# A change to a kernel

A Trainium2 kernel in raw Bass. Each change is traced through the code before it is run; then its result is given, and at the end why.

## The inputs

From the reference program:

~~~python
kernel_name = 'mk_adj_preln_d4_adj_128_38d3dd'
~~~

The reference program's inputs, by name, type and shape:

~~~text
x: float32 [64, 256, 128]
adj: float32 [256, 256]
L0_gnn_b_lin: float32 [256]
L0_gnn_a: float32 [256]
L1_gnn_Wi: float32 [128, 128]
L1_gnn_bi: float32 [128]
L1_gnn_We: float32 [256, 1]
L1_gnn_be: float32 [1]
L1_gnn_Wn: float32 [256, 128]
L1_gnn_bn: float32 [128]
L1_gnn_Wm: float32 [256, 128]
L1_gnn_bm: float32 [128]
L2_gnn_q: float32 [128, 128]
L2_gnn_k: float32 [128, 128]
L2_gnn_v: float32 [128, 128]
L3_gnn_w3_w: float32 [128, 256]
L3_gnn_w3_b: float32 [128]
L3_gnn_u3_w: float32 [128, 128]
L3_gnn_u3_b: float32 [128]
L3_gnn_w4_w: float32 [128, 256]
L3_gnn_w4_b: float32 [128]
L3_gnn_w5_w: float32 [128, 256]
L3_gnn_w5_b: float32 [128]
L3_gnn_u5_w: float32 [128, 128]
L3_gnn_u5_b: float32 [128]
~~~

## The kernel

This version passes the check below. Parts that the changes do not touch are left out, as marked.

~~~python
from contextlib import ExitStack
import concourse.bass as bass
from concourse import mybir
F32 = mybir.dt.float32
ALU = mybir.AluOpType
ACT = mybir.ActivationFunctionType
AXIS = mybir.AxisListType
P = 128
N = 256
NB = N // P
E = 256
EC = E // P
NEG_SLOPE0 = 0.2
MASK_ALPHA1 = 0.005
LN_EPS = 1e-5
STEPS = 5
LOGIT_BOUND2 = 8.0
GROUPS = 4
ROWS = P // GROUPS
LOTS_B = EC * ROWS
LOTS = 2 * LOTS_B
RING = 12
BLOCKS = GROUPS * NB
SIDES = 2
SIDE_BLOCKS = BLOCKS // SIDES
SIGNED = 3
SUMMED_EVERY, SUMMED_AT = 4, 1
SUMMED_ROWS = [row for row in range(ROWS) if row % SUMMED_EVERY == SUMMED_AT]
SUMMED_NODES = N // ROWS * len(SUMMED_ROWS)
FIRST_ROW = (30, 28)
SIGNED_FROM, SIGNED_TO = 5, 2
FIRST_SUMS = 1
LEAD = 3
POST = (dict(score=5, exp=6, transpose=11, copy=12, aggregate=15, tanh=17, residual=18),
        dict(score=5, exp=6, transpose=14, copy=16, aggregate=22, tanh=24, residual=25))
PRE = (dict(stats=36, factors=38, norm=40, transpose=45, copy=47, project=56, evacuate=59),
       dict(stats=31, factors=33, norm=35, transpose=39, copy=42, project=47, evacuate=50))
LN1 = dict(stats=20, factors=22, norm=23, transpose=28, copy=29)
L1 = dict(shift=24, project=32, exp=34, elu=35, edge_terms=40, edge_copy=42, source=43, tanh=44, mask=46, halves=47, aggregate=49, agg_copy=52, receive=56, recv_exp=58, recv_elu=59, out=61, residual=63)
LN2 = dict(stats=64, factors=66, norm=68, transpose=70, copy=72)
L2 = dict(project=78, copy=81, scores=86, tanh=89, exp=90, mask=93, aggregate=103, residual=106)
LN3 = dict(stats=107, factors=109, norm=111, transpose=115, copy=118)
L3_FROM, L3_PERIOD, L3_FIRST_MESSAGE, L3_FIRST_CANDIDATE = 118, 25, 115, 2
L3 = dict(message=0, copy=3, gates=5, reset=9, update=11, candidate=13, z_gate=15, tanh=16, state=19, transpose=21, out=22, back=23)
def layer3_lot(s, stage):
    return (L3_FROM + s * L3_PERIOD + L3[stage]) % LOTS
LOADS0, LOADS_REST = 3, 22
SETUP_REST = dict(vector_raw=12, transpose=14, vector_turned=20, product=24, vector_product=30, ready=34)
DVE_CONST_A_WIDE, DVE_CONST_ALL = 5, 9
DVE_REST_TURNED, DVE_REST_ALL = 6, 7
VECTOR_BLOCK, VECTOR_START, SCALAR_BLOCK, POOL_BLOCK, POOL_START, VECTOR_SUMMED, POOL_SIGNED = 2.67, 0.69, 3.57, 4.75, 0.1, 3.92, 5.43
AHEAD = 3
LARGEST = 3.4028234e38
VECTOR, POOL, SCALAR = range(3)
def group_half(n):
    return divmod(n, NB)
class Plan:
    def __init__(self, turn):
        self.turn, self.has_sums = turn, turn >= FIRST_SUMS
        self.entries = [self.side_entries(side) for side in range(SIDES)]
        self.lots_half = len(self.entries[0])
        self.without = [LOTS_B * (n + 1) // (LOTS_B - self.lots_half) - 1 for n in range(LOTS_B - self.lots_half)]
        self.lot_number = [sum(self.has_lot(n) for n in range(t)) for t in range(LOTS + 1)]
        self.lots_turn = self.lot_number[LOTS]
        self.sum_lots = [t for t in range(LOTS) if self.sum_blocks(t)]
        self.shares = self.share_blocks()
        self.spare = self.spare_blocks()
        self.pieces = [self.vector_pieces(t) for t in range(LOTS)]
    def side_entries(self, side):
        rows = [(FIRST_ROW[side] + n) % ROWS for n in range(ROWS)]
        summed = SUMMED_ROWS if self.has_sums else []
        return [(row, c, row in summed) for row in rows for c in range(EC) if not (row in summed and c)]
    def has_lot(self, t):
        return t % LOTS_B not in self.without
    def entry(self, t, n):
        return self.entries[n // SIDE_BLOCKS][self.lot_number[t] % self.lots_half]
    def last_lot(self, y):
        return max(t for t in range(y * LOTS_B, (y + 1) * LOTS_B) if self.has_lot(t))
    def sum_blocks(self, t):
        return [n for n in range(BLOCKS) if self.has_lot(t) and self.entry(t, n)[2]]
    def signed_blocks(self, t):
        made = []
        for order, k in enumerate(self.sum_lots):
            for place, n in enumerate(self.sum_blocks(k)):
                at = max(k - SIGNED_FROM + place * (SIGNED_FROM - SIGNED_TO) // (SIDE_BLOCKS - 1), k - k % LOTS_B)
                if at == t:
                    made.append((order, k, n, place))
        return made
    def stage_costs(self):
        vector, scalar, pool = [0.0] * LOTS, [0.0] * LOTS, [0.0] * LOTS
        def put(costs, table, at, **stages):
            for name, cost in stages.items():
                book(costs, at + table[name], cost)
        def book(costs, t, cost):
            costs[t % LOTS] += cost / 2
            costs[(t - AHEAD) % LOTS] += cost / 2
        for h in range(2):
            half = h * LOTS_B
            if self.turn or h:
                put(vector, POST[h], half, score=7, transpose=1.5, residual=3.4)
                put(scalar, POST[h], half, exp=8, copy=3, tanh=5)
            put(vector, PRE[h], half, stats=7.0)
            put(scalar, PRE[h], half, norm=7.7, copy=2.7, evacuate=32)
            put(pool, PRE[h], half, factors=12)
            if self.has_sums:
                book(pool, half, 11)
        if self.turn:
            for ln in (LN1, LN2, LN3):
                put(vector, ln, 0, stats=12.5)
                put(scalar, ln, 0, norm=15.4, copy=4.8)
                put(pool, ln, 0, factors=12)
            put(pool, L1, 0, shift=13, halves=13)
            put(vector, L1, 0, elu=10, source=8, mask=12, agg_copy=6, recv_elu=10, residual=6)
            put(scalar, L1, 0, exp=5.7, edge_copy=4.8, tanh=14.2, agg_copy=4.8, recv_exp=5.7)
            put(vector, L2, 0, mask=11.4, residual=11.8)
            put(scalar, L2, 0, copy=9.6, tanh=9.6, exp=9.5)
        for s in range(STEPS):
            for costs, stages in ((vector, dict(update=7, state=18, out=6 if s == STEPS - 1 else 0)),
                                  (scalar, dict(copy=4.8, reset=5.7, z_gate=5.7, tanh=5.7, back=4.8 if s < STEPS - 1 else 0))):
                for stage, cost in stages.items():
                    lot = layer3_lot(s, stage)
                    if self.turn >= (1 if lot >= L3_FIRST_MESSAGE else 2):
                        book(costs, lot, cost)
        return vector, scalar, pool
    def share_blocks(self):
        vector, scalar, pool = self.stage_costs()
        shares, v, s, q = [], 0.0, 0.0, 0.0
        for t in range(LOTS):
            sums = self.sum_blocks(t)
            plain = [n for n in range(BLOCKS) if n not in sums]
            def costs(share):
                d, g, a = share
                return (v + (VECTOR_START * (1 + d % 2) + d * VECTOR_BLOCK if d else 0.0), q + (POOL_START + g * POOL_BLOCK if g else 0.0), s + a * SCALAR_BLOCK)
            q += POOL_SIGNED * len(self.signed_blocks(t))
            if self.has_lot(t):
                v += len(sums) * VECTOR_SUMMED
                d, g, a = share = min(((d, len(plain) - d - a, a) for d in range(0 if sums else NB, len(plain), NB) for a in range(1, len(plain) + 1 - d)),
                                      key=lambda share: sorted(costs(share), reverse=True))
# ... lines 139 to 146 left out
    def spare_blocks(self):
        spare = [0] * LOTS
        for h in range(2):
            for at in (POST[h]["transpose"], PRE[h]["stats"], PRE[h]["stats"]):
                spare[h * LOTS_B + at] += 1
        for ln in (LN1, LN2, LN3):
            spare[ln["stats"]] += 2
        for at in (L1["elu"], L1["recv_elu"], L2["residual"]):
            spare[at] += 1
        for s in range(STEPS):
            spare[layer3_lot(s, "state")] += 2
        return spare
    def vector_pieces(self, t):
        sums = self.sum_blocks(t)
        plain = [n for n in self.shares[t][VECTOR] if n not in sums]
        pieces = []
        for side in range(SIDES):
            of_side = [n for n in plain if n // SIDE_BLOCKS == side]
            even = len(of_side) - len(of_side) % 2
            if even:
                pieces.append((of_side[0], of_side[0] + even))
            pieces += [(n, n + 1) for n in of_side[even:]]
        pieces += [(n, n + 1) for n in sums]
        held = []
        for _ in range(self.spare[t]):
            if len(pieces) > 1:
                held.insert(0, pieces.pop())
            elif pieces and pieces[0][1] - pieces[0][0] > 1:
                first, end = pieces.pop()
                middle = end - 2 if end - first > 2 else end - 1
                pieces.append((first, middle))
                held.insert(0, (middle, end))
        return pieces + held, len(pieces)
    def node(self, t, n):
        g, half = group_half(n)
        return half * P + g * ROWS + self.entry(t, n)[0]
    def signed_node(self, t, n):
        g, half = group_half(n)
        return (half * GROUPS + g) * len(SUMMED_ROWS) + SUMMED_ROWS.index(self.entry(t, n)[0])
PLANS = [Plan(turn) for turn in range(3)]
def plan_of(m):
    return PLANS[min(m, 2)]
def gnn_stack(nc, x, adj, L0_b, L0_a, L1_Wi, L1_bi, L1_We, L1_be, L1_Wn, L1_bn, L1_Wm, L1_bm, L2_q, L2_k, L2_v,
              L3_w3_w, L3_w3_b, L3_u3_w, L3_u3_b, L3_w4_w, L3_w4_b, L3_w5_w, L3_w5_b, L3_u5_w, L3_u5_b, out):
    BATCHES = x.shape[0]
    PAIRS = BATCHES // 2
    PLACE, ROUND, MADE = {}, {}, {}
    counts, number = {}, 0
    for m in range(PAIRS):
        plan = plan_of(m)
        for t in range(LOTS):
            if plan.has_lot(t):
# ... lines 199 to 206 left out
    class Turn:
        def __init__(self, m):
            self.m = m
            self.has_main = m < PAIRS
            self.has_post = [1 <= m <= PAIRS, self.has_main]
            self.has_l12 = 1 <= m <= PAIRS
            self.has_l3 = m >= 2
            self.pre_next = m < PAIRS - 1
            self.plan = plan_of(m)
        def at(self, per_turn, more):
            return per_turn * self.m + more
    def need(eng, sem, value):
        if value > 0:
            eng.wait_ge(sem, value)
    def run_turns(eng, body):
        for m in range(PAIRS + 2):
            body(Turn(m))
    with ExitStack() as ctx:
        def sb(name, shape):
            return ctx.enter_context(nc.sbuf_tensor(name, shape, F32))
        def bank(name):
            return ctx.enter_context(nc.psum_tensor(name, [P, 512], F32))
        def sem(name):
            return ctx.enter_context(nc.semaphore(name))
# ... lines 231 to 233 left out
        A = sb("A", [P, NB, N])
        AT = sb("AT", [P, NB, N])
# ... lines 236 to 252 left out
        be = sb("be", [P, 1])
        We_src = sb("We_src", [P, P])
# ... lines 255 to 262 left out
        G = sb("G", [P, P])
        W345 = sb("W345", [P, 3, P])
        qT, kT, u3T, u5T_half = (turned[:, n, :] for n in range(4))
        X0 = sb("X0", [P, 2, NB, P])
        H0 = sb("H0", [P, 2, NB, P])
        H0T = sb("H0T", [P, 2, N])
        U = sb("U", [P, 2, EC, N])
# ... lines 270 to 273 left out
        U_ceiling = sb("U_ceiling", [P, 2, SUMMED_NODES])
        signed = sb("signed", [P, SIGNED, SIDE_BLOCKS, N])
        W = sb("W", [P, 2, EC, N])
        ring = sb("ring", [P, RING, GROUPS, NB * N])
        st0 = sb("st0", [P, NB, 6])
        mv0 = sb("mv0", [P, NB, 2])
        var0 = sb("var0", [P, NB])
        rstd0 = sb("rstd0", [P, NB])
        minus_mean0 = sb("minus_mean0", [P, NB])
        shift0 = sb("shift0", [P, NB])
        neg_score = sb("neg_score", [P, NB, N])
        prob = neg_score
        probT = sb("probT", [P, NB, N])
        neg_max = sb("neg_max", [P, NB])
        row_sum = sb("row_sum", [P, NB])
        inv_sum = sb("inv_sum", [P, NB])
        half_inv = sb("half_inv", [P, NB])
        tanh0 = sb("tanh0", [P, NB, P])
        a_wide = tanh0
        X1 = sb("X1", [P, 4, P])
        X1_shifted = sb("X1_shifted", [P, 4, P])
        X2 = sb("X2", [P, 4, P])
        X3 = sb("X3", [P, 4, P])
        X3_held = sb("X3_held", [P, 4, P])
        OUT = sb("OUT", [P, 4, P])
        st = sb("st", [P, 3, 4, 6])
        mv = sb("mv", [P, 3, 4, 2])
        var = sb("var", [P, 3, 4])
        rstd = sb("rstd", [P, 3, 4])
        minus_mean = sb("minus_mean", [P, 3, 4])
        shift = sb("shift", [P, 3, 4])
        h1 = sb("h1", [P, 4, P])
        h1T = sb("h1T", [P, 2 * N])
        exp1 = sb("exp1", [P, 2 * N])
        xhT = sb("xhT", [P, 2 * N])
        xh = sb("xh", [P, 4, P])
        src_bias = sb("src_bias", [P, 4])
        edge = sb("edge", [P, 2, NB, N])
        edge_sum = sb("edge_sum", [P, 2 * N])
        aggT = sb("aggT", [P, 2 * N])
        selfT = sb("selfT", [P, 2 * N])
        HV = sb("HV", [P, 4, P + 1])
        weight2 = sb("weight2", [P, 2, NB, N])
        inv2 = sb("inv2", [P, 4])
        h2, h2T, exp1r, YT, recvT, logit2 = h1, h1T, exp1, exp1, aggT, edge
        raw3 = logit2[:].rearrange("p y r n -> p (y r n)")[:, 0:6 * P].rearrange("p (n k) -> p n k", n=3)
        raw2, rawu = (weight2[:, 0, n].rearrange("p (n k) -> p n k", n=2) for n in range(NB))
        maskT_tmp = weight2[:, 1]
        h3T = sb("h3T", [P, 2 * N])
        h3 = sb("h3", [P, 4, P])
        mT = sb("mT", [P, 2 * N])
        tr = sb("tr", [P, 2 * N])
        rh = sb("rh", [P, 2 * N])
        diff = sb("diff", [P, 2 * N])
        S = [bank("S0"), bank("S1")]
        W_bank = [bank("W0"), bank("W1")]
        W_scalar = side = [bank("V0"), bank("V1")]
        R0, R1 = bank("R0"), bank("R1")
        loaded = sem("loaded")
# ... lines 333 to 337 left out
        freed = [sem(f"freed{n}") for n in range(RING)]
# ... lines 339 to 354 left out
        edge_psum, src_ready, xh_ready, edge_tanh, edge_ready = (sem(n) for n in "edge_psum src_ready xh_ready edge_tanh edge_ready".split())
# ... lines 356 to 360 left out
        exp2_ready, weight2_ready, agg2_psum, inv2_ready, x3_ready = (sem(n) for n in "exp2_ready weight2_ready agg2_psum inv2_ready x3_ready".split())
# ... lines 362 to 366 left out
        def layer3_at(turn, t):
            pair = turn.m - 1 if t >= L3_FIRST_MESSAGE else turn.m - 2
            if t == L3_FIRST_MESSAGE:
                step, p = 0, L3["message"]
            else:
                step, p = divmod((t - L3_FROM) % LOTS, L3_PERIOD)
                if t in (L3_FIRST_CANDIDATE, L3_FIRST_CANDIDATE + 1):
                    p = {L3_FIRST_CANDIDATE: L3["candidate"], L3_FIRST_CANDIDATE + 1: L3["candidate"] - 1}[t]
                if step == 0 and p == L3["message"]:
                    step = STEPS
            return pair, step, (p if 0 <= pair < PAIRS and step < STEPS else None)
        def layer3_parts(pair, s):
            if pair < PAIRS - 1 or s == 0:
                return [(slice(0, 2 * N), slice(0, 2 * NB), R0, R1, STEPS * pair + s + 1, (STEPS - 1) * pair + s)]
            return [(slice(y * N, (y + 1) * N), slice(y * NB, (y + 1) * NB), (R0, S[0])[y], (R1, S[1])[y],
                     STEPS * pair + 2 * s + y, (STEPS - 1) * pair + (2 * s - 2 + y if s > 1 else 1)) for y in range(2)]
        def rows(ap):
            return ap.rearrange("p (r d) -> p r d", d=P)
        block = ctx.enter_context(nc.Block())
        @block.sync
        def _(sp):
            def load(dst, src, done=loaded_rest):
                sp.dma_start(dst, src, allow_slow_non_contiguous=True).then_inc(done, 16)
            sp.sem_inc(out_stored, 16)
            sp.dma_start(X0[:, 0], x_rows[0]).then_inc(x_loaded, 16)
            load(A[:], adj.rearrange("(r p) j -> p r j", p=P), loaded)
            load(a_col[:], L0_a.rearrange("(c p) -> p c", p=P), loaded)
# ... lines 394 to 410 left out
            def body(turn):
                for y in range(2):
                    if turn.has_main and (y == 0 or turn.pre_next):
# ... lines 414 to 416 left out
                        b = turn.at(2, y + 1)
                        sp.dma_start(X0[:, 1 - y], x_rows[b]).then_inc(x_loaded, 16)
                if turn.has_l3:
                    sp.wait_ge(out_ready, turn.at(1, -1))
# ... lines 421 to 431 left out
        def _(gp):
            gp.memset(ident[:], 0.0).then_inc(gp_const, 1)
            gp.wait_ge(gp_const, 1)
            gp.affine_select(out=ident[:], in_=ident[:], compare_op=ALU.not_equal, fill=1.0, base=0,
                             pattern=[[-1, P]], channel_multiplier=1).then_inc(gp_const, 1)
            gp.wait_ge(dve_const, 1)
            def factors(var_, minus_mean_, rstd_, shift_, width, sem_in, sem_rstd, sem_shift, value):
                gp.wait_ge(sem_in, value)
                gp.tensor_tensor(rstd_, var_, minus_half[:, 0:width], ALU.pow).then_inc(sem_rstd, 1)
                gp.wait_ge(sem_rstd, value)
                gp.tensor_tensor(shift_, minus_mean_, rstd_, ALU.mult).then_inc(sem_shift, 1)
            def pre(value):
                factors(var0[:], minus_mean0[:], rstd0[:], shift0[:], NB, pre_eps, pre_rstd, pre_shift, value)
            def norm(n, turn):
                factors(var[:, n], minus_mean[:, n], rstd[:, n], shift[:, n], 4, ln_eps[n], ln_rstd[n], ln_shift[n], turn.at(1, 0))
            def blocks(turn, t):
                y, p = divmod(t, LOTS_B)
                if p == 0:
                    gp.wait_ge(u_ready, turn.at(2, y + 1))
                    gp.wait_ge(w_ready, turn.at(2, y + 1))
                    if turn.plan.has_sums:
                        gp.tensor_scalar(U_floor[:, y], U_signed[:, y], sigma_limit[:], None, ALU.min)
                        gp.tensor_scalar(U_ceiling[:, y], U_signed[:, y], sigma_limit[:], None, ALU.max).then_inc(clamps_ready, 1)
                for order, k, n, at in turn.plan.signed_blocks(t):
                    number = len(turn.plan.sum_lots) * (turn.m - FIRST_SUMS) + order
                    if at == 0 and k == min(n for n in turn.plan.sum_lots if n >= y * LOTS_B):
                        gp.wait_ge(clamps_ready, turn.at(2, y + 1 - 2 * FIRST_SUMS))
                    if at == 0 and number >= SIGNED:
                        taken = divmod(number - SIGNED, len(turn.plan.sum_lots))
                        taken = taken[0] + FIRST_SUMS, turn.plan.sum_lots[taken[1]]
                        gp.wait_ge(by_dve[PLACE[taken]], MADE[(*taken, VECTOR)])
                    i = turn.plan.signed_node(k, n)
                    made = gp.tensor_scalar(signed[:, number % SIGNED, at], W_signed[:, y], U_ceiling[:, y, i:i + 1], U_floor[:, y, i:i + 1], ALU.min, ALU.max)
                    if at == SIDE_BLOCKS - 1:
                        made.then_inc(signed_ready, 1)
                if not turn.plan.shares[t][POOL]:
                    return
                place = PLACE[turn.m, t]
                need(gp, freed[place], ROUND[turn.m, t])
                for n in turn.plan.shares[t][POOL]:
                    g, half = group_half(n)
                    i, c = turn.plan.node(t, n), turn.plan.entry(t, n)[1]
                    last = gp.tensor_scalar(ring[:, place, g, half * N:(half + 1) * N], W[:, y, c], LARGEST,
                                            U[:, y, c, i:i + 1], ALU.min, ALU.max)
                last.then_inc(by_pool[place], 1)
            def layer1(t, turn):
                pair = turn.at(1, 0)
                if t == L1["shift"]:
                    if turn.m == 1:
                        gp.wait_ge(loaded_rest, 16 * LOADS_REST)
                        gp.wait_ge(dve_rest_const, DVE_REST_ALL)
                    need(gp, x2_ready, turn.at(1, -1))
                    gp.wait_ge(x1_ready, turn.at(2, 0))
                    gp.tensor_tensor(X1_shifted[:], X1[:], bm_half[:].unsqueeze(1).to_broadcast([P, 4, P]), ALU.add).then_inc(x1_shifted, 1)
                if t == L1["halves"]:
                    gp.wait_ge(edge_ready, pair)
                    gp.tensor_tensor(edge_sum[:].rearrange("p (y n) -> p y n", y=2), edge[:, :, 0], edge[:, :, 1], ALU.add).then_inc(edge_halves, 1)
            pre(1)
            def body(turn):
                for t in range(LOTS):
                    y, p = divmod(t, LOTS_B)
                    if turn.has_main:
                        blocks(turn, t)
                    if turn.has_l12:
                        layer1(t, turn)
                    if p == PRE[y]["factors"] and turn.has_main and (y == 0 or turn.pre_next):
                        pre(turn.at(2, y + 2))
                    for n, ln in enumerate((LN1, LN2, LN3)):
                        if t == ln["factors"] and turn.has_l12:
                            norm(n, turn)
            run_turns(gp, body)
        @block.vector
        def _(dve):
            def constant(ins, step, done=dve_const):
                ins.then_inc(done, 1)
                dve.wait_ge(done, step)
# ... lines 508 to 529 left out
            def setup_rest(t):
                if t == SETUP_REST["vector_raw"]:
# ... lines 532 to 538 left out
                    constant(dve.tensor_tensor(bias3[:, 2:3], cols[:, 4:5], cols[:, 6:7], ALU.add), 1, dve_rest_const)
                    constant(dve.tensor_scalar(bias3[:, 0:2], bias3[:, 0:2], 0.5, None, ALU.mult), 2, dve_rest_const)
                    constant(dve.tensor_scalar(maskT_tmp, AT[:], 0.0, -0.5 * MASK_ALPHA1, ALU.not_equal, ALU.mult), 3, dve_rest_const)
                    constant(dve.tensor_scalar(maskT_tmp, maskT_tmp, 0.5 * MASK_ALPHA1, None, ALU.add), 4, dve_rest_const)
                    dve.scalar_tensor_tensor(maskT[:], AT[:], 0.5, maskT_tmp, ALU.mult, ALU.add)
                if t == SETUP_REST["vector_turned"]:
                    dve.wait_ge(pe_rest_const, 1)
                    dve.tensor_copy(turned[:, 0:3], R1[:, 0:3 * P].rearrange("p (n k) -> p n k", n=3))
                    dve.tensor_scalar(turned[:, 3], R1[:, 3 * P:4 * P], 0.5, None, ALU.mult)
                    constant(dve.tensor_copy(W345[:], R0[:, 0:3 * P].rearrange("p (n k) -> p n k", n=3)), 5, dve_rest_const)
                    constant(dve.tensor_tensor(W345[:, 0], W345[:, 0], W345[:, 1], ALU.subtract), DVE_REST_TURNED, dve_rest_const)
                if t == SETUP_REST["vector_product"]:
                    dve.wait_ge(pe_rest_const, 2)
                    constant(dve.tensor_copy(G[:], R0[:, 0:P]), DVE_REST_ALL, dve_rest_const)
            lot = dict(pieces=[], done=0)
            def start_lot(turn, t):
                pieces, at_once = turn.plan.pieces[t]
                lot.update(turn=turn, t=t, pieces=pieces, done=0)
                need(dve, freed[PLACE[turn.m, t]], ROUND[turn.m, t])
                if t % LOTS_B == 0:
                    dve.wait_ge(w_ready, turn.at(2, t // LOTS_B + 1))
                while lot["done"] < at_once:
                    one_piece()
            def one_piece():
                if lot["done"] == len(lot["pieces"]):
                    return
                t = lot["t"]
                y, p = divmod(t, LOTS_B)
                turn = lot["turn"]
                place = PLACE[turn.m, t]
                first, end = lot["pieces"][lot["done"]]
                row, c, is_sum = turn.plan.entry(t, first)
                g, half = group_half(first)
                w = W_bank[y][:, c * N:(c + 1) * N]
                if is_sum:
                    number, at = len(turn.plan.sum_lots) * (turn.m - FIRST_SUMS) + turn.plan.sum_lots.index(t), first % SIDE_BLOCKS
                    if at == 0:
                        dve.wait_ge(signed_ready, number + 1)
# ... lines 577 to 592 left out
            def finish_lot():
                while lot["done"] < len(lot["pieces"]):
                    one_piece()
# ... lines 596 to 610 left out
            def post(p, y, value, lots_done):
                if p == POST[1 - y]["score"]:
                    dve.wait_ge(*lots_done)
                    need(dve, probT_psum, value - 1)
                    for r in range(NB):
                        last = dve.tensor_tensor_reduce(neg_score[:, r], S[y][:, r * N:(r + 1) * N], A[:, r], -1.0, LARGEST,
                                                        ALU.add, ALU.min, accum_out=neg_max[:, r:r + 1])
                    last.then_inc(max_ready, 1)
                if p == POST[1 - y]["transpose"]:
                    dve.wait_ge(prob_ready, value)
                    dve.reciprocal(inv_sum[:], row_sum[:]).then_inc(inv_ready, 1)
                    one_piece()
                    dve.wait_ge(inv_ready, value)
                    dve.tensor_scalar(half_inv[:], inv_sum[:], 0.5, None, ALU.mult).then_inc(half_inv_ready, 1)
                if p == POST[1 - y]["residual"]:
                    dve.wait_ge(tanh0_ready, value)
                    dve.scalar_tensor_tensor(X1[:, NB * y:NB * y + NB], tanh0[:], 0.5, X0[:, y], ALU.mult,
                                             ALU.add).then_inc(x1_ready, 1)
            def stats(t, ln, n, src, pair):
                if t == ln["stats"]:
                    for r in range(4):
                        last = dve.bn_stats(st[:, n, r], src[:, r])
                    last.then_inc(ln_stats[n], 1)
                    one_piece()
                    dve.wait_ge(ln_stats[n], pair)
                    for r in range(4):
                        last = dve.bn_aggr(mv[:, n, r], st[:, n, r])
                    last.then_inc(ln_mv[n], 1)
                    one_piece()
                    dve.wait_ge(ln_mv[n], pair)
                    dve.tensor_scalar(minus_mean[:, n], mv[:, n, :, 0], -1.0, None, ALU.mult)
                    dve.tensor_scalar(var[:, n], mv[:, n, :, 1], LN_EPS, None, ALU.add).then_inc(ln_eps[n], 1)
            def elu(bank_, bias, exp_, dst, sem_exp, sem_min, sem_out, turn):
                dve.wait_ge(sem_exp, turn.at(1, 0))
                dve.tensor_scalar(exp_[:], exp_[:], 1.0, 1.0, ALU.min, ALU.subtract).then_inc(sem_min, 1)
                one_piece()
                dve.wait_ge(sem_min, turn.at(1, 0))
                dve.scalar_tensor_tensor(dst[:], bank_[:], bias, exp_[:], ALU.add, ALU.max).then_inc(sem_out, 1)
            def layer1(t, turn):
                pair = turn.at(1, 0)
                if t == LN1["stats"]:
                    dve.wait_ge(x1_ready, turn.at(2, 0))
                stats(t, LN1, 0, X1, pair)
                if t == L1["elu"]:
                    elu(W_bank[1], cols[:, 0:1], exp1, xhT, xh_exp, xh_min, xhT_ready, turn)
                if t == L1["source"]:
                    dve.wait_ge(xh_ready, pair)
                    for n in range(4):
                        last = dve.tensor_tensor_reduce(exp1[:, n * P:(n + 1) * P], xh[:, n], We_src[:], 0.5, be[:],
                                                        ALU.mult, ALU.add, accum_out=src_bias[:, n:n + 1])
                    last.then_inc(src_ready, 1)
                if t == L1["mask"]:
                    dve.wait_ge(edge_tanh, pair)
                    for y in range(2):
                        last = dve.scalar_tensor_tensor(edge[:, y], edge[:, y], 1.0, maskT[:], ALU.add, ALU.mult)
                    last.then_inc(edge_ready, 1)
                if t == L1["agg_copy"]:
                    dve.wait_ge(agg1_psum, pair)
                    dve.tensor_tensor(selfT[:], xhT[:], S[1][:], ALU.mult).then_inc(selfT_ready, 1)
                if t == L1["recv_elu"]:
                    elu(S[1], cols[:, 1:2], exp1r, recvT, recv_exp, recv_min, recvT_ready, turn)
                if t == L1["residual"]:
                    dve.wait_ge(out1_psum, pair)
                    dve.wait_ge(x1_shifted, pair)
                    dve.tensor_tensor(X2[:], S[1][:].rearrange("p (r d) -> p r d", r=4), X1_shifted[:],
                                      ALU.add).then_inc(x2_ready, 1)
            def layer2(t, turn):
                pair = turn.at(1, 0)
                if t == LN2["stats"]:
                    dve.wait_ge(x2_ready, pair)
                stats(t, LN2, 1, X2, pair)
                if t == L2["mask"]:
                    dve.wait_ge(exp2_ready, pair)
                    dve.tensor_tensor(weight2[:], weight2[:], AT[:].unsqueeze(1).to_broadcast([P, 2, NB, N]),
                                      ALU.mult).then_inc(weight2_ready, 1)
                if t == L2["residual"]:
                    dve.wait_ge(agg2_psum, pair)
                    for y, bank_ in enumerate((S[0], W_bank[0])):
                        sums = bank_[:, 0:NB * (P + 1)].rearrange("p (r d) -> p r d", r=NB)
                        last = dve.reciprocal(inv2[:, NB * y:NB * y + NB], sums[:, :, P])
                    last.then_inc(inv2_ready, 1)
                    one_piece()
                    dve.wait_ge(inv2_ready, pair)
                    need(dve, x3_held, turn.at(16, -16))
                    for n in range(4):
                        bank_, r = (S[0], W_bank[0])[n // NB], n % NB
                        last = dve.scalar_tensor_tensor(X3[:, n], bank_[:, r * (P + 1):r * (P + 1) + P], inv2[:, n:n + 1],
                                                        X2[:, n], ALU.mult, ALU.add)
                    last.then_inc(x3_ready, 1)
            def layer3(t, turn):
                if turn.has_l12:
                    if t == LN3["stats"]:
                        dve.wait_ge(x3_ready, turn.at(1, 0))
                    stats(t, LN3, 2, X3, turn.at(1, 0))
                pair, s, p = layer3_at(turn, t)
                if p is None:
                    return
                for cols_, blocks_, messages, gates, step, _ in layer3_parts(pair, s):
                    if p == L3["update"]:
                        dve.wait_ge(tr_ready, step)
                        dve.scalar_tensor_tensor(rh[:, cols_], tr[:, cols_], 1.0, h3T[:, cols_], ALU.add, ALU.mult).then_inc(rh_ready, 1)
                    if p == L3["state"]:
                        dve.wait_ge(cand_ready, step)
                        dve.tensor_tensor(diff[:, cols_], messages[:, cols_], h3T[:, cols_], ALU.subtract).then_inc(diff_ready, 1)
                        one_piece()
                        dve.wait_ge(diff_ready, step)
                        dve.wait_ge(tz_ready, step)
                        dve.scalar_tensor_tensor(messages[:, cols_], gates[:, cols_], 1.0, diff[:, cols_], ALU.add,
                                                 ALU.mult).then_inc(gated_ready, 1)
                        one_piece()
                        dve.wait_ge(gated_ready, step)
                        dve.scalar_tensor_tensor(h3T[:, cols_], messages[:, cols_], 0.5, h3T[:, cols_], ALU.mult,
                                                 ALU.add).then_inc(state_ready, 1)
                    if p == L3["out"] and s == STEPS - 1:
                        dve.wait_ge(state_psum, step)
                        dve.wait_ge(out_stored, turn.at(32, -48))
                        dve.wait_ge(x3_held, 16 * (pair + 1))
                        dve.tensor_tensor(OUT[:, blocks_], rows(gates[:, cols_]), X3_held[:, blocks_], ALU.add).then_inc(out_ready, 1)
# ... lines 729 to 731 left out
            def half_done(turn, y):
                last = turn.m - 1 + y, plan_of(turn.m - 1 + y).last_lot(1 - y)
                return freed[PLACE[last]], ROUND[last] + 1
# ... lines 735 to 752 left out
        def _(act):
# ... lines 754 to 767 left out
            def pre(p, y, value):
# ... lines 769 to 773 left out
                if p == PRE[1 - y]["copy"]:
                    act.wait_ge(h0T_psum, value)
                    act.activation(H0T[:, y], side[y][:, 0:N], ACT.Copy).then_inc(h0T_ready, 1)
                if p == PRE[1 - y]["evacuate"]:
                    act.wait_ge(uw_psum, value)
# ... lines 779 to 786 left out
                    act.activation(W_signed[:, y], W_bank[y][:, N:2 * N], ACT.Identity, scale=sigma[:])
                    act.activation(W[:, y], W_bank[y][:].rearrange("p (c n) -> p c n", c=EC), ACT.Copy).then_inc(u_evacuated, 1)
                    act.wait_ge(u_evacuated, value)
                    act.activation(W_scalar[y][:], W_bank[y][:], ACT.Copy).then_inc(w_ready, 1)
            def post(p, y, value):
                if p == POST[1 - y]["exp"]:
                    act.wait_ge(max_ready, value)
                    for r in range(NB):
                        last = act.activation(prob[:, r], neg_score[:, r], ACT.Exp, bias=neg_max[:, r:r + 1], scale=-1.0,
                                              accum_out=row_sum[:, r:r + 1])
                    last.then_inc(prob_ready, 1)
                if p == POST[1 - y]["copy"]:
                    act.wait_ge(probT_psum, value)
                    act.activation(probT[:], side[y][:].rearrange("p (r i) -> p r i", r=NB), ACT.Copy).then_inc(probT_ready, 1)
                if p == POST[1 - y]["tanh"]:
                    act.wait_ge(attn_psum, value)
                    act.wait_ge(half_inv_ready, value)
                    for r in range(NB):
                        last = act.activation(tanh0[:, r], side[y][:, r * P:(r + 1) * P], ACT.Tanh, scale=half_inv[:, r:r + 1])
                    last.then_inc(tanh0_ready, 1)
            def norm(t, ln, n, src, dst, pair):
                if t == ln["norm"]:
                    act.wait_ge(ln_shift[n], pair)
                    for r in range(4):
                        last = act.activation(dst[:, r], src[:, r], ACT.Relu, bias=shift[:, n, r:r + 1], scale=rstd[:, n, r:r + 1])
                    last.then_inc(h_ready[n], 1)
            def layer1(t, turn):
                pair = turn.at(1, 0)
                norm(t, LN1, 0, X1, h1, pair)
                if t == LN1["copy"]:
                    act.wait_ge(hT_psum[0], pair)
                    act.activation(h1T[:], S[1][:], ACT.Copy).then_inc(hT_ready[0], 1)
                if t == L1["exp"]:
                    act.wait_ge(xh_psum, pair)
                    act.activation(exp1[:], W_bank[1][:], ACT.Exp, bias=cols[:, 0:1]).then_inc(xh_exp, 1)
                if t == L1["edge_copy"]:
                    act.wait_ge(edge_psum, pair)
                    act.activation(xh[:], W_bank[1][:].rearrange("p (r d) -> p r d", r=4), ACT.Copy).then_inc(xh_ready, 1)
                if t == L1["tanh"]:
                    act.wait_ge(src_ready, pair)
# ... lines 827 to 832 left out
                if t == L1["agg_copy"]:
                    act.wait_ge(agg1_psum, pair)
                    act.activation(aggT[:], W_bank[1][:], ACT.Copy).then_inc(aggT_ready, 1)
                if t == L1["recv_exp"]:
                    act.wait_ge(recv_psum, pair)
                    act.activation(exp1r[:], S[1][:], ACT.Exp, bias=cols[:, 1:2]).then_inc(recv_exp, 1)
            def layer2(t, turn):
                pair = turn.at(1, 0)
                norm(t, LN2, 1, X2, h2, pair)
                if t == LN2["copy"]:
                    act.wait_ge(hT_psum[1], pair)
                    act.activation(h2T[:], W_bank[0][:], ACT.Copy).then_inc(hT_ready[1], 1)
                if t == L2["copy"]:
                    act.wait_ge(y_psum, pair)
                    act.activation(YT[:], S[0][:], ACT.Copy).then_inc(yT_ready, 1)
                    act.activation(HV[:, :, 0:P], W_bank[0][:].rearrange("p (r d) -> p r d", r=4), ACT.Copy).then_inc(hv_ready, 1)
                if t == L2["tanh"]:
                    act.wait_ge(logit_psum, pair)
                    for y, bank_ in enumerate((S[0], W_bank[0])):
                        last = act.activation(logit2[:, y], bank_[:].rearrange("p (r n) -> p r n", r=NB), ACT.Tanh,
                                              scale=float(P) ** -0.5 / LOGIT_BOUND2)
                    last.then_inc(tanh2_ready, 1)
                if t == L2["exp"]:
                    act.wait_ge(tanh2_ready, pair)
                    act.activation(weight2[:], logit2[:], ACT.Exp, scale=LOGIT_BOUND2).then_inc(exp2_ready, 1)
            def layer3(t, turn):
                if turn.has_l12:
                    norm(t, LN3, 2, X3, h3, turn.at(1, 0))
                    if t == LN3["copy"]:
                        act.wait_ge(hT_psum[2], turn.at(1, 0))
                        act.activation(h3T[:], R1[:], ACT.Copy).then_inc(hT_ready[2], 1)
                pair, s, p = layer3_at(turn, t)
                if p is None:
                    return
                for cols_, blocks_, messages, gates, step, _ in layer3_parts(pair, s):
                    if p == L3["copy"]:
                        act.wait_ge(m_psum, step)
                        act.activation(mT[:, cols_], messages[:, cols_], ACT.Copy).then_inc(mT_ready, 1)
                    if p == L3["reset"]:
                        act.wait_ge(r_psum, step)
                        act.activation(tr[:, cols_], gates[:, cols_], ACT.Tanh, bias=bias3[:, 1:2], scale=0.5).then_inc(tr_ready, 1)
                    if p == L3["z_gate"]:
                        act.wait_ge(z_psum, step)
                        act.activation(gates[:, cols_], gates[:, cols_], ACT.Tanh, bias=bias3[:, 0:1], scale=0.5).then_inc(tz_ready, 1)
                    if p == L3["tanh"]:
                        act.wait_ge(cand_psum, step)
                        act.activation(messages[:, cols_], messages[:, cols_], ACT.Tanh, bias=bias3[:, 2:3]).then_inc(cand_ready, 1)
                    if p == L3["back"] and s < STEPS - 1:
                        act.wait_ge(state_psum, step)
                        act.activation(h3[:, blocks_], rows(gates[:, cols_]), ACT.Copy).then_inc(state_back, 1)
# ... lines 883 to 902 left out
        def _(pe):
            def mm(dst, lhsT, rhs, start=True, stop=True):
                return pe.matmul(dst, lhsT, rhs, start=start, stop=stop)
# ... lines 906 to 933 left out
            def lot(turn, t):
# ... lines 935 to 949 left out
                for g in range(GROUPS):
                    row, c, _ = turn.plan.entry(t, g * NB)
                    last = pe.matmul(S[y][g * ROWS:(g + 1) * ROWS, :], a_window[:, c, ROWS - 1 - row:2 * ROWS - 1 - row],
                                     ring[:, place, g], start=False, stop=t == turn.plan.last_lot(y), skip_group_check=True)
                last.then_inc(freed[place], 1)
            def pre(p, y, value, bank_read=None):
                if p == PRE[1 - y]["transpose"]:
# ... lines 957 to 968 left out
            def post(p, y, value):
# ... lines 970 to 975 left out
                if p == POST[1 - y]["aggregate"]:
# ... lines 977 to 980 left out
                    last.then_inc(attn_psum, 1)
            def turn_blocks(n, bank_):
                for r in range(4):
                    last = pe.transpose(bank_[:, r * P:(r + 1) * P], (h1, h2, h3)[n][:, r], ident[:])
                last.then_inc(hT_psum[n], 1)
            def layer1(t, turn):
# ... lines 987 to 990 left out
                if t == L1["project"]:
                    pe.wait_ge(hT_ready[0], pair)
                    mm(W_bank[1][:], Wi[:], h1T[:]).then_inc(xh_psum, 1)
                if t == L1["edge_terms"]:
                    pe.wait_ge(xhT_ready, pair)
                    mm(S[1][:], We_tgt_wide[:], xhT[:])
                    for n in range(4):
                        last = pe.transpose(W_bank[1][:, n * P:(n + 1) * P], xhT[:, n * P:(n + 1) * P], ident[:])
                    last.then_inc(edge_psum, 1)
                if t == L1["aggregate"]:
                    pe.wait_ge(xh_ready, pair)
                    pe.wait_ge(edge_ready, pair)
                    for y in range(2):
# ... lines 1004 to 1018 left out
            def layer2(t, turn):
# ... lines 1020 to 1023 left out
                if t == L2["project"]:
                    pe.wait_ge(hT_ready[1], pair)
                    pe.wait_ge(max_ready, turn.at(2, 1 if turn.has_main else 0))
                    mm(S[0][:], G[:], h2T[:])
                    for n in range(4):
# ... lines 1029 to 1038 left out
                if t == L2["aggregate"]:
                    pe.wait_ge(weight2_ready, pair)
                    for y, bank_ in enumerate((S[0], W_bank[0])):
                        for i in range(NB):
# ... lines 1043 to 1046 left out
            def layer3(t, turn):
                if t == LN3["transpose"] and turn.has_l12:
                    pe.wait_ge(h_ready[2], turn.at(1, 0))
                    need(pe, out_ready, turn.at(1, -1))
                    turn_blocks(2, R1)
                pair, s, p = layer3_at(turn, t)
                if p is None:
                    return
                for cols_, blocks_, messages, gates, step, back in layer3_parts(pair, s):
                    if p == L3["message"]:
                        if s == 0:
                            pe.wait_ge(h_ready[2], pair + 1)
                        else:
                            pe.wait_ge(state_back, back)
                        for n in range(blocks_.start, blocks_.stop, NB):
                            for r in range(NB):
                                last = mm(messages[:, n * P:(n + NB) * P], h3[:, n + r], AT[:, r], r == 0, r == NB - 1)
                        last.then_inc(m_psum, 1)
                    if p == L3["gates"]:
                        pe.wait_ge(mT_ready, step)
                        if s == 0:
                            pe.wait_ge(hT_ready[2], pair + 1)
                        mm(gates[:, cols_], W345[:, 1], mT[:, cols_], True, False)
                        mm(gates[:, cols_], u3T, h3T[:, cols_], False, True).then_inc(r_psum, 1)
                        mm(messages[:, cols_], W345[:, 2], mT[:, cols_], True, False)
                    if p == L3["candidate"]:
                        pe.wait_ge(tr_ready, step)
                        pe.matmul(gates[:, cols_], W345[:, 0], mT[:, cols_], start=False, stop=True,
                                  skip_group_check=True).then_inc(z_psum, 1)
                        pe.wait_ge(rh_ready, step)
                        mm(messages[:, cols_], u5T_half, rh[:, cols_], False, True).then_inc(cand_psum, 1)
                    if p == L3["transpose"]:
                        pe.wait_ge(state_ready, step)
                        pe.wait_ge(tz_ready, step)
                        for n in range(blocks_.start, blocks_.stop):
                            last = pe.transpose(gates[:, n * P:(n + 1) * P], h3T[:, n * P:(n + 1) * P], ident[:])
                        last.then_inc(state_psum, 1)
# ... lines 1084 to 1107 left out
_INS = ["x", "adj", "L0_gnn_b_lin", "L0_gnn_a", "L1_gnn_Wi", "L1_gnn_bi", "L1_gnn_We", "L1_gnn_be", "L1_gnn_Wn",
# ... lines 1109 to 1111 left out
def kernel(**inputs):
# ... lines 1113 to 1117 left out
    for name in _INS:
        a = np.ascontiguousarray(inputs[name])
        arrays[f"in_{name}"] = a
        args.append(nc.dram_tensor(f"in_{name}", a.shape, mybir.dt.from_np(a.dtype), kind="ExternalInput").ap())
    out = nc.dram_tensor("out", inputs["x"].shape, F32, kind="ExternalOutput").ap()
# ... lines 1123 to 1126 left out
~~~

## The check

Each version is built for the chip and then run in the instruction-level simulator with its race detector on. The run must end, and the outputs must be finite and agree with the reference within bounds. A version can fail by a data race, a semaphore race, a deadlock, NaN or inf, wrong values, a read of memory that it has not written, or a refusal by the build. The simulator fills memory that was never written with NaN and refuses most reads of bytes that still belong to an earlier tile.

## Change 1, to the kernel above

~~~diff
--- before.py
+++ after.py
@@ -48,7 +48,7 @@
 SETUP_REST = dict(vector_raw=12, transpose=14, vector_turned=20, product=24, vector_product=30, ready=34)
 DVE_CONST_A_WIDE, DVE_CONST_ALL = 5, 9
 DVE_REST_TURNED, DVE_REST_ALL = 6, 7
-VECTOR_BLOCK, VECTOR_START, SCALAR_BLOCK, POOL_BLOCK, POOL_START, VECTOR_SUMMED, POOL_SIGNED = 2.67, 0.69, 3.57, 4.75, 0.1, 3.92, 5.43
+VECTOR_BLOCK, VECTOR_START, SCALAR_BLOCK, POOL_BLOCK, POOL_START, VECTOR_SUMMED, POOL_SIGNED = 2.69, 0.8, 3.57, 4.52, 0.1, 3.95, 5.4
 AHEAD = 3
 LARGEST = 3.4028234e38
 VECTOR, POOL, SCALAR = range(3)
@@ -115,7 +115,7 @@
             put(vector, L2, 0, mask=11.4, residual=11.8)
             put(scalar, L2, 0, copy=9.6, tanh=9.6, exp=9.5)
         for s in range(STEPS):
-            for costs, stages in ((vector, dict(update=7, state=18, out=6 if s == STEPS - 1 else 0)),
+            for costs, stages in ((vector, dict(update=7, state=20.5, out=6 if s == STEPS - 1 else 0)),
                                   (scalar, dict(copy=4.8, reset=5.7, z_gate=5.7, tanh=5.7, back=4.8 if s < STEPS - 1 else 0))):
                 for stage, cost in stages.items():
                     lot = layer3_lot(s, stage)
@@ -177,6 +177,8 @@
                 pieces.append((first, middle))
                 held.insert(0, (middle, end))
         return pieces + held, len(pieces)
+    def sums_first(self, t):
+        return self.entry(t, self.pieces[t][0][0][0])[2]
     def node(self, t, n):
         g, half = group_half(n)
         return half * P + g * ROWS + self.entry(t, n)[0]
@@ -288,8 +290,7 @@
         row_sum = sb("row_sum", [P, NB])
         inv_sum = sb("inv_sum", [P, NB])
         half_inv = sb("half_inv", [P, NB])
-        tanh0 = sb("tanh0", [P, NB, P])
-        a_wide = tanh0
+        a_wide = sb("a_wide", [P, NB, P])
         X1 = sb("X1", [P, 4, P])
         X1_shifted = sb("X1_shifted", [P, 4, P])
         X2 = sb("X2", [P, 4, P])
@@ -315,8 +316,8 @@
         HV = sb("HV", [P, 4, P + 1])
         weight2 = sb("weight2", [P, 2, NB, N])
         inv2 = sb("inv2", [P, 4])
-        h2, h2T, exp1r, YT, recvT, logit2 = h1, h1T, exp1, exp1, aggT, edge
-        raw3 = logit2[:].rearrange("p y r n -> p (y r n)")[:, 0:6 * P].rearrange("p (n k) -> p n k", n=3)
+        h2, h2T, exp1r, YT, recvT = h1, h1T, exp1, exp1, aggT
+        raw3 = edge[:].rearrange("p y r n -> p (y r n)")[:, 0:6 * P].rearrange("p (n k) -> p n k", n=3)
         raw2, rawu = (weight2[:, 0, n].rearrange("p (n k) -> p n k", n=2) for n in range(NB))
         maskT_tmp = weight2[:, 1]
         h3T = sb("h3T", [P, 2 * N])
@@ -460,6 +461,8 @@
                         taken = divmod(number - SIGNED, len(turn.plan.sum_lots))
                         taken = taken[0] + FIRST_SUMS, turn.plan.sum_lots[taken[1]]
                         gp.wait_ge(by_dve[PLACE[taken]], MADE[(*taken, VECTOR)])
+                    if at == SIDE_BLOCKS - 1:
+                        need(gp, freed[PLACE[turn.m, k]], ROUND[turn.m, k])
                     i = turn.plan.signed_node(k, n)
                     made = gp.tensor_scalar(signed[:, number % SIGNED, at], W_signed[:, y], U_ceiling[:, y, i:i + 1], U_floor[:, y, i:i + 1], ALU.min, ALU.max)
                     if at == SIDE_BLOCKS - 1:
@@ -554,7 +557,8 @@
             def start_lot(turn, t):
                 pieces, at_once = turn.plan.pieces[t]
                 lot.update(turn=turn, t=t, pieces=pieces, done=0)
-                need(dve, freed[PLACE[turn.m, t]], ROUND[turn.m, t])
+                if not turn.plan.sums_first(t):
+                    need(dve, freed[PLACE[turn.m, t]], ROUND[turn.m, t])
                 if t % LOTS_B == 0:
                     dve.wait_ge(w_ready, turn.at(2, t // LOTS_B + 1))
                 while lot["done"] < at_once:
@@ -624,7 +628,7 @@
                     dve.tensor_scalar(half_inv[:], inv_sum[:], 0.5, None, ALU.mult).then_inc(half_inv_ready, 1)
                 if p == POST[1 - y]["residual"]:
                     dve.wait_ge(tanh0_ready, value)
-                    dve.scalar_tensor_tensor(X1[:, NB * y:NB * y + NB], tanh0[:], 0.5, X0[:, y], ALU.mult,
+                    dve.scalar_tensor_tensor(X1[:, NB * y:NB * y + NB], side[y][:, 0:NB * P].rearrange("p (r d) -> p r d", r=NB), 0.5, X0[:, y], ALU.mult,
                                              ALU.add).then_inc(x1_ready, 1)
             def stats(t, ln, n, src, pair):
                 if t == ln["stats"]:
@@ -656,7 +660,7 @@
                 if t == L1["source"]:
                     dve.wait_ge(xh_ready, pair)
                     for n in range(4):
-                        last = dve.tensor_tensor_reduce(exp1[:, n * P:(n + 1) * P], xh[:, n], We_src[:], 0.5, be[:],
+                        last = dve.tensor_tensor_reduce(exp1[:, n * P:(n + 1) * P], W_bank[1][:, n * P:(n + 1) * P], We_src[:], 0.5, be[:],
                                                         ALU.mult, ALU.add, accum_out=src_bias[:, n:n + 1])
                     last.then_inc(src_ready, 1)
                 if t == L1["mask"]:
@@ -681,8 +685,9 @@
                 stats(t, LN2, 1, X2, pair)
                 if t == L2["mask"]:
                     dve.wait_ge(exp2_ready, pair)
-                    dve.tensor_tensor(weight2[:], weight2[:], AT[:].unsqueeze(1).to_broadcast([P, 2, NB, N]),
-                                      ALU.mult).then_inc(weight2_ready, 1)
+                    for y, bank_ in enumerate((S[0], W_bank[0])):
+                        last = dve.tensor_tensor(weight2[:, y], bank_[:].rearrange("p (r n) -> p r n", r=NB), AT[:], ALU.mult)
+                    last.then_inc(weight2_ready, 1)
                 if t == L2["residual"]:
                     dve.wait_ge(agg2_psum, pair)
                     for y, bank_ in enumerate((S[0], W_bank[0])):
@@ -802,7 +807,7 @@
                     act.wait_ge(attn_psum, value)
                     act.wait_ge(half_inv_ready, value)
                     for r in range(NB):
-                        last = act.activation(tanh0[:, r], side[y][:, r * P:(r + 1) * P], ACT.Tanh, scale=half_inv[:, r:r + 1])
+                        last = act.activation(side[y][:, r * P:(r + 1) * P], side[y][:, r * P:(r + 1) * P], ACT.Tanh, scale=half_inv[:, r:r + 1])
                     last.then_inc(tanh0_ready, 1)
             def norm(t, ln, n, src, dst, pair):
                 if t == ln["norm"]:
@@ -849,12 +854,14 @@
                 if t == L2["tanh"]:
                     act.wait_ge(logit_psum, pair)
                     for y, bank_ in enumerate((S[0], W_bank[0])):
-                        last = act.activation(logit2[:, y], bank_[:].rearrange("p (r n) -> p r n", r=NB), ACT.Tanh,
+                        last = act.activation(bank_[:], bank_[:], ACT.Tanh,
                                               scale=float(P) ** -0.5 / LOGIT_BOUND2)
                     last.then_inc(tanh2_ready, 1)
                 if t == L2["exp"]:
                     act.wait_ge(tanh2_ready, pair)
-                    act.activation(weight2[:], logit2[:], ACT.Exp, scale=LOGIT_BOUND2).then_inc(exp2_ready, 1)
+                    for bank_ in (S[0], W_bank[0]):
+                        last = act.activation(bank_[:], bank_[:], ACT.Exp, scale=LOGIT_BOUND2)
+                    last.then_inc(exp2_ready, 1)
             def layer3(t, turn):
                 if turn.has_l12:
                     norm(t, LN3, 2, X3, h3, turn.at(1, 0))
~~~

### Trace

**Step 1. The diff, hunk by hunk.**
- Cost constants and `state=20.5`: planner numbers, which move blocks between `VECTOR`, `POOL` and `SCALAR`.
- `sums_first(t)`: new Plan method, reading `pieces` and `entry`.
- `tanh0` dropped. `a_wide` becomes its own SBUF tensor of the same shape.
- `logit2` dropped. `raw3` now names `edge` directly.
- Pool: at `at == SIDE_BLOCKS - 1`, a new wait on `freed[PLACE[turn.m, k]]`.
- Vector `start_lot`: the `freed` wait is skipped when `sums_first`.
- Layer 0 tanh and residual: tanh is in place in `side[y]` (V0/V1), and Vector reads that bank.
- `L1["source"]`: `in0` becomes `W_bank[1]` instead of `xh`.
- L2 tanh, exp and mask: tanh and exp are in place in S0/W0. Vector multiplies the banks by `AT` into `weight2`.

**Step 2. Costs and `sums_first`: can the index fail?**
`self.pieces[t][0][0][0]` needs a non-empty piece list. With no sums, `d` ranges from `NB` = 2, so plain pieces exist. With sums, `d` may be 0, but `pieces += [(n, n + 1) for n in sums]` supplies four.

The spare loop pops only while `len(pieces) > 1` or splits a wide piece, so the first stays first. `self.pieces` is set in `__init__` before any call. Lots without an entry have no `PLACE`, so `start_lot` cannot serve them. Part of `share_blocks` is left out; the printed range and `min` remain valid for any positive costs. The index is safe.

**Step 3. Which lots are `sums_first`?**
Side 0 starts at row 30: rows 30, 31 and 0 use entries 0 to 5, and row 1 (1 % 4 == 1) is entry 6. The pattern repeats every 7. Side 1 starts at 28: row 29 is entry 2, row 1 is entry 9. The sides are at 6 and 2 modulo 7, so a lot has at most one summed side of four blocks.

Plain pieces precede sums, so `sums_first` holds exactly when `d` is 0. In turn 0 `summed` is empty, the flag is False and the old wait remains.

**Step 4. Does the skipped wait leave ring writes unordered?**
For a `sums_first` lot the first piece has `n` = 0 or 4, so `first % SIDE_BLOCKS` is 0 and `dve.wait_ge(signed_ready, number + 1)` runs before it. On Pool the new `need(gp, freed[...], ROUND[...])` precedes the place-3 instruction, whose completion does `made.then_inc(signed_ready, 1)`. That increment is number + 1 for this lot, so Vector's write follows the tensor engine's read of the slot's previous content.

The order passes through Pool. The remaining three sums and any held pieces follow on Vector's queue. Where `d` is above 0, Vector keeps its own wait. The body of the sum after that wait is left out, but the wait comes first. Ordered.

**Step 5. Can Pool's earlier wait deadlock or race on a count?**
For place 3, `k - 5 + 3 * 3 // 3` is k - 2, clipped to the half's start. At k = 66 it is 64; in the middle, k = 40 gives 38; at k = 120 it gives 118. Pool thus waits at most two lots ahead.

The lines assigning `PLACE` are left out. With `RING` = 12 in rotation, the awaited release would be a lot about 13 positions back. Its Pool blocks are already issued, and the stage tables place producers before consumers, so nothing near position k - 13 needs Pool beyond k - 2.

The count cannot overshoot: the next increment on that place is for lot k itself, which needs these sums. No cycle is shown.

**Step 6. `a_wide` and `raw3`.**
Space is unchanged: one [P, 2, 128] tensor replaces another. The printed former uses of `tanh0` are replaced, as are those of `logit2`. The writer of `a_wide` is in a left-out line and uses the same name as before. `raw3` covers the same bytes.

**Step 7. In-place tanh in `side[y]`: who writes the bank next?**
ACT waits `attn_psum`, reads and writes fp32 slices of 128 columns, then increments `tanh0_ready`. Vector waits it and reads 256 columns. The operands are one PSUM and one SBUF (`X0`), and the Trainium skill's PSUM page allows one PSUM tensor input. The fp32 write from ACT is also legal.

Is the bank overwritten before the residual ends? In half h the post and pre stages serve 1 - h, while scalar blocks use `W_scalar[h]`, so those differ. The next occupant is the H0 transpose into `side[y]` at lot 45 (half 0) or 64 + 39.

That needs H0, whose norm needs Pool's factors at 38 or 33, which wait `pre_eps` from Vector's stats at 36 or 31. Those come after the residuals at 18 or 25 on Vector's FIFO queue. The printed tensor-engine wait is left out, but it reads H0, so the chain stands on data flow. ACT's later `W_scalar[y]` write waits `uw_psum`, further along the same chain. Closed.

**Step 8. `L1["source"]` from `W_bank[1]`.**
The transposes give `edge_psum`; ACT copies the bank to `xh` and increments `xh_ready`; Vector waits this, so the two reads of the bank do not coincide. Values equal `xh`: block n at columns n * 128.

The next tensor write to this bank in layer 1 is `aggregate`, with `pe.wait_ge(edge_ready, pair)`. `edge_ready` follows Vector's mask, which waits `edge_tanh`, and ACT waits `src_ready`. Source is thus finished. The layer 0 projection for y = 1 at lot 56 comes after the aggregate is copied out. `We_src` is SBUF, so only one input is PSUM.

**Step 9. L2 in place: order and hold.**
Tanh waits `logit_psum` and writes [P, 512], the whole bank, as does exp after `tanh2_ready`. `exp2_ready` rides on the second exp, and ACT's queue is FIFO. Vector then multiplies each bank, viewed as [P, 2, 256], by `AT`, one PSUM input again.

The old `weight2[:, y]` mapping was S0 for y = 0 and W0 for y = 1, and the new one is the same.

Can another writer enter S0/W0 between lots 89 and 93? `aggregate` writes them after `pe.wait_ge(weight2_ready, pair)`, and that follows both Vector reads. Half 1's lots use S1/W1. The y = 0 projection is at 64 + 47 = 111, after the residual's. The last pair's split layer 3 uses S0 only for s >= 1, from lot (118 + 25) % 128 = 15 of turn PAIRS + 1, when L2 no longer runs.

**Step 10. `weight2` and `edge` reuse.**
The writer of `weight2` moves from ACT to Vector. For pair 2 onward Vector waited `agg2_psum` in the previous residual, so the tensor reads are done. For pair 1, `raw2`/`rawu` share those bytes, but Vector waited `pe_rest_const` in setup, and Vector's last read of `maskT_tmp` is covered by its later waits on `dve_rest_const`. Both halves are written before the aggregate.

`edge` has one writing stage fewer. Its next ACT write is a turn later than the former L2 tanh, so any earlier reader has more cover.

**Step 11. Forecast.**
No fault follows from the printed lines. The riskiest new access is the ring write without its own `freed` wait, closed by Pool's `need(gp, freed[...], ...)` before `made.then_inc(signed_ready, 1)`. Next is Vector's read of `side[y]`, closed by the chain from Vector's own later stats. Residual doubt lies in the left-out lines. A pass is expected.

Verdict before the run: it passes the check (chance of passing: 88 in 100).

### Result

The version passed the check.

## Why change 1 passed

A near version failed with a data race:

~~~text
PsumBankConflict: PSUM bank conflict (core 0): DVE READ(W1) and the earlier Activation READ(W1) both use PSUM bank 3, partitions 0-31, and nothing orders them: the earlier instruction is Activation instruction #501 and engine DVE is only synchronized with Activation instructions through #487.
Prior Instruction I-32883 : ACT Activation wait:S[edge_psum]>=1 out=[dt.float32@xh_set:[[512, 128], [1, 512]]] in=[dt.float32@W1_set:[[512, 128], [1, 512]], 0, 1, 0] func=ActivationFunctionType.Copy  update:S[xh_ready]++1
[cut]
~~~

From that version to this one:

~~~diff
--- before.py
+++ after.py
@@ -659,5 +659,5 @@
                     elu(W_bank[1], cols[:, 0:1], exp1, xhT, xh_exp, xh_min, xhT_ready, turn)
                 if t == L1["source"]:
-                    dve.wait_ge(edge_psum, pair)
+                    dve.wait_ge(xh_ready, pair)
                     for n in range(4):
                         last = dve.tensor_tensor_reduce(exp1[:, n * P:(n + 1) * P], W_bank[1][:, n * P:(n + 1) * P], We_src[:], 0.5, be[:],
~~~

The easiest place to break is `L1["source"]`. Its `in0` moved from SBUF `xh` to `W_bank[1][:, n * P:(n + 1) * P]`, the bank that ACT copies at `edge_copy`. Both engines only read it, and that is still a conflict: the Trainium skill's PSUM page says two engines on one bank and quadrant collide, "reads against reads included". The message applies the same rule.

`dve.wait_ge(xh_ready, pair)` keeps this version right. ACT's copy increments `xh_ready` on completion, so Vector's first reduce starts after the copy. The copy itself waits `edge_psum`, so the transposes are finished too. The next stage that appears to write that bank, `aggregate` (its matmuls are left out; `agg_copy` reads `W_bank[1]` after `agg1_psum`), waits `edge_ready`, which follows Vector's `mask` and therefore the source reads.

The near version differs in this one wait: `dve.wait_ge(edge_psum, pair)`. That released Vector and ACT together once the transposes were done. The message names the pair: `DVE READ(W1)` against the Activation read with `wait:S[edge_psum]>=1` and `update:S[xh_ready]++1`, instruction #501, with DVE synchronized only through #487. In the kernel before the change, Vector read `xh`, so `xh_ready` carried the data, and Vector did not touch the bank in that stage. By the skill page the near version would risk `PSUM_COLLISION` on a chip if the reads overlap; not run.

The trace in hindsight. The forecast was right. Step 8 decided it: "Vector waits this, so the two reads of the bank do not coincide" is the very order the near version lacked, though step 11 ranked the ring write and the `side[y]` read as riskier.

Recounted, no conclusion of a step is false, but two of step 5's examples are not real cases: summed lots are 2 or 6 modulo 8, so `k` is never 40 or 120. The rest holds: the summed entries repeat every 7 from 6 and 2, place 3 falls at k - 2, and the lots 111 and 15 are right.

Step 5 guessed at the omitted `PLACE` lines. Step 2 leaned on omitted parts of `share_blocks`, step 4 on the omitted sum body, step 7 on an omitted tensor-engine wait, step 8 on the omitted matmuls of `aggregate`, and step 10 on the omitted first setup reads. The pass settles these doubts for the simulator; it settles nothing about the chip.

To carry over. When an operand moves from an SBUF copy to the PSUM bank it was copied from, check that the reader waits for the copy's completion and not only for the bank's producer, since two engines' reads of one bank and quadrant also collide.
